# A change to a kernel

A Trainium2 kernel in Tile. Each change is traced through the code before it is run; then its result is given, and at the end why.

## The inputs

The reference program's inputs, by name, type and shape:

~~~text
x: float32 [128, 128, 256]
adj: float32 [128, 128, 128]
L0_gnn_w_se: float32 [3, 256]
L0_gnn_b_se: float32 [3]
L0_gnn_conv1_w: float32 [256, 256, 1]
L0_gnn_bn1_g: float32 [256]
L0_gnn_bn1_b: float32 [256]
L0_gnn_bn1_m: float32 [256]
L0_gnn_bn1_v: float32 [256]
L0_gnn_conv2_w: float32 [256, 256, 17]
L0_gnn_bn2_g: float32 [256]
L0_gnn_bn2_b: float32 [256]
L0_gnn_bn2_m: float32 [256]
L0_gnn_bn2_v: float32 [256]
L0_gnn_w_msg: float32 [256, 256]
L0_gnn_b_msg: float32 [256]
L0_gnn_w_ih: float32 [768, 512]
L0_gnn_b_ih: float32 [768]
L0_gnn_w_hh: float32 [768, 256]
L0_gnn_b_hh: float32 [768]
L1_gnn_W1: float32 [5, 256, 512]
L1_gnn_b1: float32 [5, 512]
L1_gnn_W2: float32 [5, 512, 256]
L1_gnn_b2: float32 [5, 256]
L1_gnn_fusion_w: float32 [5]
~~~

## The kernel

This version passes the check below. Parts that the changes do not touch are left out, as marked.

~~~python
from contextlib import ExitStack
import numpy as np
import concourse.bass as bass
import concourse.tile as tile
from concourse import mybir
from concourse._compat import with_exitstack
FP = mybir.dt.float32
AF = mybir.ActivationFunctionType
ALU = mybir.AluOpType
PSUM = bass.MemoryType.PSUM
DRAM = bass.MemoryType.DRAM
B, N, D = 128, 128, 256
TAPS, PAD = 17, 8
HID = 512
EPS = 1e-5
P = 128
GB = 4
NQ = B // GB
F = 48
OB = F - TAPS + 1
NB = N // OB
BG = P // NB
BQ = BG // GB
NBAT = B // BG
NF = F // 2 - 1
NSLOT = 72
HB = NB // 2 * F
SB = 16
QS = SB // GB
NBLK = B // SB
GROUPS = [list(range(25)), list(range(9)), [0, 9, 10, 11, 12, 13, 14],
          [6, 7, 8, 12, 13, 14], [3, 4, 5, 9, 10, 11]]
NG = len(GROUPS)
SIZES = [len(g) for g in GROUPS]
OFFS = [sum(SIZES[:i]) for i in range(NG)]
NR = sum(SIZES)
NN = 25
RP = 64
WIDE = 32
def _runs():
    out = []
    for g, nodes in enumerate(GROUPS):
        i = 0
        while i < len(nodes):
            j = i
            while j + 1 < len(nodes) and nodes[j + 1] == nodes[j] + 1:
                j += 1
            out.append((OFFS[g] + i, nodes[i], j - i + 1))
            i = j + 1
    return out
# ... lines 51 to 53 left out
    tap = np.zeros((TAPS, NSLOT))
# ... lines 55 to 82 left out
    fwd, inv, tap = _fourier()
# ... lines 84 to 103 left out
        for role, factors in roles.items():
# ... lines 105 to 120 left out
    at, o = {}, 0
    for name, a in parts.items():
        at[name] = (o, o + a.shape[1])
        o += a.shape[1]
    return np.concatenate(list(parts.values()), 1).astype(np.float32), at
CONSTS, CAT = _constants()
VECS = [("bn1_g", 2), ("bn1_b", 2), ("bn1_m", 2), ("bn1_v", 2), ("bn2_g", 2), ("bn2_b", 2),
# ... lines 128 to 132 left out
NVEC = _o
class Lane:
    def __init__(self, programs, ahead=1, weight=1.0):
        self.waiting, self.ahead, self.weight = list(programs), ahead, weight
        self.running = []
        self.done = 0.0
    def fill(self, now):
        while self.waiting and len(self.running) < self.ahead:
            self.running.append([self.waiting.pop(0), now])
        return bool(self.running)
    def first(self):
        return min(self.running, key=lambda r: r[1])
class Order:
    def __init__(self):
        self.now = 0.0
    def run(self, *lanes, until=None):
        for lane in lanes:
            lane.done = 0.0
        while True:
            live = [lane for lane in lanes if lane.fill(self.now)]
            if not live or (until is not None and until not in live):
                return
            live.sort(key=lambda lane: lane.done / lane.weight)
            picks = [(lane, lane.first()) for lane in live]
            lane, r = next((p for p in picks if p[1][1] <= self.now),
                           min(picks, key=lambda p: p[1][1]))
            self.now = max(self.now, r[1])
            step = next(r[0], None)
            if step is None:
                lane.running.remove(r)
                continue
            self.now += step[0]
            lane.done += step[0]
            r[1] = self.now + step[1]
@with_exitstack
def kernel_body(ctx: ExitStack, tc: tile.TileContext, x, adj, consts, vecs, w_se, conv1_w,
# ... lines 169 to 171 left out
    dr = ctx.enter_context(tc.tile_pool(name="dr", bufs=1, space=DRAM))
    cp = ctx.enter_context(tc.tile_pool(name="cp", bufs=1))
    wp = ctx.enter_context(tc.tile_pool(name="wp", bufs=1))
    f2 = ctx.enter_context(tc.tile_pool(name="f2", bufs=2))
    pacc = ctx.enter_context(tc.tile_pool(name="pacc", bufs=4, space=PSUM))
    ptmp = ctx.enter_context(tc.tile_pool(name="ptmp", bufs=4, space=PSUM))
    hTd = [dr.tile([P, 2, 512], FP, name=f"hTd{q}") for q in range(NQ)]
    wfd = dr.tile([NSLOT, D, D], FP, name="wfd")
    yd = [dr.tile([P, F, D], FP, name=f"yd{b}") for b in range(NBAT)]
    x1d = [dr.tile([SB, WIDE, D], FP, name=f"x1d{b}") for b in range(NBLK)]
    cst = cp.tile([P, CONSTS.shape[1]], FP, name="cst")
    nc.scalar.dma_start(out=cst, in_=consts)
    vec = cp.tile([P, NVEC], FP, name="vec")
    nc.scalar.dma_start(out=vec, in_=vecs)
    def c(name):
        a, b = CAT[name]
        return cst[:, a:b]
    def v(name, i=None):
        a, b = VAT[name]
        return vec[:, a:b] if i is None else vec[:, a + i:a + i + 1]
    ident = c("ident")
    fwd, inv = c("fwd"), c("inv")
    def weight(pool, src, shape, pattern, name, eng, **kw):
        t = pool.tile(shape, FP, name=name)
        eng.dma_start(out=t, in_=src.rearrange(pattern, p=P, **kw))
        return t
    c1w = weight(wp, conv1_w, [P, 2, D], "(k p) o -> p k o", "c1w", nc.scalar)
    wse = weight(wp, w_se, [P, 2, 67], "(k p) o -> p k o", "wse", nc.scalar)
    wmsg = weight(wp, w_msg, [P, 2, D], "(k p) o -> p k o", "wmsg", nc.scalar)
    bmsg = cp.tile([P, D], FP, name="bmsg")
    nc.scalar.dma_start(out=bmsg, in_=b_msg.partition_broadcast(P))
    scl, sft = {}, {}
    for bn in ("bn1", "bn2"):
        s = cp.tile([P, 2], FP, name=f"s_{bn}")
        nc.vector.tensor_scalar(s, v(bn + "_v"), EPS, None, op0=ALU.add)
        nc.gpsimd.tensor_tensor(s, s, c("mhalf")[:, :2], ALU.pow)
        nc.vector.tensor_mul(s, s, v(bn + "_g"))
        t = cp.tile([P, 2], FP, name=f"t_{bn}")
        nc.vector.tensor_mul(t, v(bn + "_m"), s)
        nc.vector.tensor_sub(t, v(bn + "_b"), t)
        scl[bn], sft[bn] = s, t
    brz = cp.tile([P, 4], FP, name="brz")
    nc.vector.tensor_add(brz, v("b_ih")[:, 0:4], v("b_hh")[:, 0:4])
    prow = ptmp.tile([P, 4, P], FP, tag="tmp", name="prow")
    for i, a in enumerate((scl["bn1"][:, 0:1], scl["bn1"][:, 1:2], sft["bn1"][:, 0:1],
                           sft["bn1"][:, 1:2])):
        wide = f2.tile([P, P], FP, tag="wide", name=f"wide{i}")
        nc.vector.tensor_copy(wide, a.to_broadcast([P, P]))
        nc.tensor.matmul(prow[:, i], wide, ident, start=True, stop=True)
    brow = cp.tile([P, D], FP, name="brow")
    nc.vector.tensor_copy(brow, prow[:, 2:4].rearrange("p a c -> p (a c)"))
    for k in range(2):
        nc.vector.tensor_mul(c1w[:, k], c1w[:, k], prow[:, 0:2].rearrange("p a c -> p (a c)"))
    wse9 = wp.tile([P, 2, WIDE], FP, name="wse9")
    nc.vector.memset(wse9, 0.0)
    for role in range(3):
        nc.vector.tensor_copy(wse9[:, :, 3 * role:3 * role + 3], wse[:, :, :3])
    pbs = ptmp.tile([P, 512], FP, tag="tmp", name="pbs")
    nc.tensor.matmul(pbs[:, :1], c("sel"), v("b_se"), start=True, stop=True)
    bse = cp.tile([P, 1], FP, name="bse")
    nc.vector.tensor_copy(bse, pbs[:, :1])
    emb = c("emb")
    embb = cp.tile([P, 4], FP, name="embb")
    nc.vector.scalar_tensor_tensor(embb, emb[:, 4:8], bse, emb[:, 8:12],
                                   op0=ALU.mult, op1=ALU.add)
    def layernorm(dst, src, tag):
        st = f2.tile([P, 4, 6], FP, tag=tag + "st", name="st")
        mv = f2.tile([P, 4, 2], FP, tag=tag + "mv", name="mv")
        rs = f2.tile([P, 4], FP, tag=tag + "rs", name="rs")
        for t in range(4):
            nc.vector.bn_stats(st[:, t], src[:, t])
            nc.vector.bn_aggr(mv[:, t], st[:, t])
        nc.vector.tensor_scalar(rs, mv[:, :, 1], EPS, None, op0=ALU.add)
        nc.gpsimd.tensor_tensor(rs, rs, c("mhalf")[:, :4], ALU.pow)
        for t in range(4):
            nc.vector.tensor_scalar(dst[:, t], src[:, t], mv[:, t, 0:1], rs[:, t:t + 1],
                                    op0=ALU.subtract, op1=ALU.mult)
    lab = ExitStack()
    ab = lab.enter_context(tc.tile_pool(name="ab", bufs=2, side="right"))
    xf = lab.enter_context(tc.tile_pool(name="xf", bufs=1, side="right"))
    X = xf.tile([P, 2, F, P], FP, name="X")
    XA, LOADED, A_DONE, B_DONE, G_DONE, C_DONE = {}, set(), set(), set(), {-1}, set()
    def load_x(t, q):
        for j in range(GB):
            nc.sync.dma_start(out=t[j * WIDE:(j + 1) * WIDE],
                              in_=x[q * GB + j].rearrange("(t n) c -> n t c", n=WIDE))
    def load_xa(q):
        LOADED.add(q)
        XA[q] = ab.tile([P, 4, D], FP, tag="xa", name=f"xa{q}", bufs=3)
        load_x(XA[q], q)
    def stage_a(q):
        while q // BQ and q // BQ - 1 not in B_DONE:
            yield 0.0, 1.0
        for n in (q, q + 1):
            if n not in LOADED and n < NQ and n // BQ == q // BQ:
                load_xa(n)
        yield 0.0, 3.0 if q % BQ == 0 else 0.0
        xn = XA.pop(q)
        layernorm(xn, xn, "a")
        yield 0.0, 8.0
        hT = ab.tile([P, 2, 512], FP, tag="hTa", name=f"hTa{q}")
        for cc in range(2):
            ph = ptmp.tile([P, 4, GB, WIDE], FP, tag="tmp", name=f"ph{q}_{cc}")
            for t in range(4):
                nc.tensor.transpose(ph[:, t].rearrange("p j n -> p (j n)"),
                                    xn[:, t, cc * P:(cc + 1) * P], ident)
            nc.scalar.activation(
                hT[:, cc].rearrange("p (j t n) -> p t j n", j=GB, t=4), ph, AF.Relu)
        yield 0.9, 2.5
        nc.gpsimd.dma_start(out=hTd[q], in_=hT)
        h1 = ab.tile([P, GB, D], FP, tag="h1", name=f"h1{q}")
        for h in range(2):
            pc = ptmp.tile([P, 2, D], FP, tag="tmp", name=f"pc{q}_{h}")
            for i in range(2):
                for k in range(2):
                    nc.tensor.matmul(pc[:, i], hT[:, k, (2 * h + i) * N:(2 * h + i + 1) * N],
                                     c1w[:, k], start=(k == 0), stop=(k == 1))
            s = slice(2 * h, 2 * h + 2)
            nc.vector.tensor_tensor(h1[:, s], pc, brow[:, None, :].to_broadcast([P, 2, D]),
                                    ALU.add)
            nc.gpsimd.tensor_scalar(h1[:, s], h1[:, s], 0.0, None, op0=ALU.max)
            yield 1.75, 2.5 * h
        for h in range(2):
            for k in range(2):
                pf = ptmp.tile([P, 2, D], FP, tag="tmp", name=f"pf{q}_{k}_{h}")
                for i in range(2):
                    nc.tensor.matmul(pf[:, i, :F * NB], h1[:, 2 * h + i, k * P:(k + 1) * P],
                                     fwd, start=True, stop=True)
                g0 = (q % BQ * GB + 2 * h) * NB
                dst = X[:, k, :, g0:g0 + 2 * NB].rearrange("p f (g b) -> p f g b", b=NB)
                src = pf[:, :, :F * NB].rearrange("p g (f b) -> p f g b", b=NB)
                if k == 0:
                    nc.vector.tensor_copy(dst, src)
                else:
                    nc.scalar.activation(dst, src, AF.Copy)
            yield 1.3, 0.0
        A_DONE.add(q)
    def load_taps(tw):
        wts = []
        for n in range(4):
            wt = tw.tile([P, 16, D], FP, tag="wt", name=f"wt{n}", bufs=4)
            src = conv2_w.rearrange("(r n i) t o -> n t r i o", r=4, n=4)[n]
            for r in range(4):
                nc.sync.dma_start(out=wt[32 * r:32 * r + 16], in_=src[:16, r])
            nc.sync.dma_start(out=wt[16::32], in_=src[16])
            wts.append(wt)
        return wts
    def tap_weights(tw, wts):
        for n in range(4):
            for m in range(8):
                st = tw.tile([NSLOT, 4, 512], FP, tag="ws", name=f"ws{n}_{m}")
                for r in range(4):
                    pw = pacc.tile([P, 512], FP, tag="acc", name=f"pw{n}_{m}_{r}")
                    rows = slice(32 * r, 32 * r + TAPS)
                    nc.tensor.matmul(
                        pw[:NSLOT], c("tap")[rows],
                        wts[n][rows, 2 * m:2 * m + 2].rearrange("t i o -> t (i o)"),
                        start=True, stop=True)
                    if r == 3:
                        nc.vector.tensor_copy(st[:, r], pw[:NSLOT])
                    else:
                        nc.scalar.activation(st[:, r], pw[:NSLOT], AF.Copy)
                i0 = 16 * n + 2 * m
                nc.gpsimd.dma_start(
                    out=wfd.rearrange("s (r i) o -> s r i o", r=4)[:, :, i0:i0 + 2],
                    in_=st.rearrange("s r (i o) -> s r i o", i=2))
                yield 0.9, 1.2
    def stage_b(bat):
        while not all(q in A_DONE for q in range(bat * BQ, (bat + 1) * BQ)):
            yield 0.0, 0.5
        WF = {}
        def load_w(f):
            w = WF[f] = xf.tile([P, 2, 3, D], FP, tag="wf", name=f"wf{bat}_{f}", bufs=3)
            a, n = (0, 2) if f == 0 else (3 * f - 1, 3)
            for k in range(2):
                nc.sync.dma_start(out=w[:, k, :n],
                                  in_=wfd[a:a + n, k * P:(k + 1) * P].rearrange("s p o -> p s o"))
        XS = {}
        def add_x(f):
            XS[f] = xf.tile([P, 2, P], FP, tag="xs", name=f"xs{bat}_{f}", bufs=3)
            nc.gpsimd.tensor_tensor(XS[f], X[:, :, 2 * f], X[:, :, 2 * f + 1], ALU.add)
        for f in range(2):
            load_w(f)
        add_x(1)
        yield 0.0, 2.0
        late = None
        for f in range(NF + 1):
            if f + 2 <= NF:
                load_w(f + 2)
                add_x(f + 2)
            w = WF.pop(f)
            y = xf.tile([P, 2, D], FP, tag="y", name=f"y{bat}_{f}", bufs=3)
            if f == 0:
                pa = pacc.tile([P, 2, D], FP, tag="acc", name=f"pa{bat}_{f}")
                for s in range(2):
                    for k in range(2):
                        nc.tensor.matmul(pa[:, s], X[:, k, s], w[:, k, s],
                                         start=(k == 0), stop=(k == 1))
                nc.vector.tensor_copy(y, pa)
            else:
                pa = pacc.tile([P, D], FP, tag="acc", name=f"pa{bat}_{f}")
                pb = pacc.tile([P, 2, D], FP, tag="acc", name=f"pb{bat}_{f}")
                xs = XS.pop(f)
                for k in range(2):
                    nc.tensor.matmul(pa, xs[:, k], w[:, k, 0], start=(k == 0), stop=(k == 1))
                for s, part in ((0, 1), (1, 0)):
                    for k in range(2):
                        nc.tensor.matmul(pb[:, s], X[:, k, 2 * f + part], w[:, k, 1 + s],
                                         start=(k == 0), stop=(k == 1))
                pac = f2.tile([P, D], FP, tag="pac", name=f"pac{bat}_{f}")
                nc.scalar.activation(pac, pa, AF.Copy)
                nc.vector.tensor_tensor(y, pac[:, None, :].to_broadcast([P, 2, D]), pb, ALU.add)
            if late is not None:
                nc.gpsimd.dma_start(out=yd[bat][:, 2 * f - 2:2 * f], in_=late)
            late = y
            yield 1.7 if f == 0 else 2.6, 1.0
        nc.gpsimd.dma_start(out=yd[bat][:, F - 2:F], in_=late)
        B_DONE.add(bat)
    IN, X1 = {}, {}
    def load_c(q):
        hT = io.tile([P, 2, 512], FP, tag="hT", name=f"hT{q}")
        nc.sync.dma_start(out=hT, in_=hTd[q])
        ad = io.tile([P, GB, N], FP, tag="adj", name=f"adj{q}")
        nc.sync.dma_start(out=ad, in_=adj[q * GB:(q + 1) * GB].rearrange("b n m -> n b m"))
        IN[q] = [hT, ad]
    def load_c2(q):
        yt = io.tile([HB, 2 * GB, D], FP, tag="yt", name=f"yt{q}")
        x0 = q % BQ * 2 * GB
        nc.sync.dma_start(
            out=yt, in_=yd[q // BQ].rearrange("(x b) f c -> (b f) x c", b=NB // 2)
            [:, x0:x0 + 2 * GB])
        xt = io.tile([P, 4, D], FP, tag="xt", name=f"xt{q}")
        load_x(xt, q)
        IN[q] += [yt, xt]
    def stage_c(q):
        while q - 1 not in G_DONE:
            yield 0.0, 0.5
        if q == 0:
            load_c(0)
            yield 0.0, 4.0
        hT, ad = IN[q][:2]
        if q + 1 < NQ:
            load_c(q + 1)
        pse = ptmp.tile([P, 512], FP, tag="tmp", name=f"pse{q}")
# ... lines 416 to 419 left out
        ef = fr.tile([P, 4, N], FP, tag="r", name=f"ef{q}")
# ... lines 421 to 427 left out
        lr = fr.tile([P, 2, N], FP, tag="lr", name=f"lr{q}")
        nc.gpsimd.tensor_tensor(lr, ef[:, 0::2], ef[:, 1::2], ALU.mult)
        yield 0.5, 0.0
        msgs = []
        for h in range(2):
            pm = ptmp.tile([P, 2, D], FP, tag="tmp", name=f"pm{q}_{h}")
# ... lines 434 to 438 left out
            msg = fr.tile([P, 2, D], FP, tag=f"msg{h}", name=f"msg{q}_{h}")
# ... lines 440 to 443 left out
        pds = [(ptmp, pacc)[i % 2].tile([P, N], FP, tag=("tmp", "acc")[i % 2], name=f"pd{q}_{i}")
               for i in range(GB)]
        pt = ptmp.tile([P, GB, N], FP, tag="tmp", name=f"pt{q}")
        aT = fr.tile([P, GB, N], FP, tag="z", name=f"aT{q}")
# ... lines 448 to 456 left out
        xm = fr.tile([P, 2, 512], FP, tag="xnmp", name=f"xnmp{q}")
        for h in range(2):
            px = ptmp.tile([P, 2, 2, N], FP, tag="tmp", name=f"px{q}_{h}")
# ... lines 460 to 466 left out
        while q // BQ not in B_DONE:
# ... lines 468 to 471 left out
        yt, xt = IN.pop(q)[2:]
        xc = fr.tile([P, 2, 512], FP, tag="xc", name=f"xc{q}")
        for co in range(2):
            pc = pacc.tile([P, 512], FP, tag="acc", name=f"pi{q}_{co}")
# ... lines 476 to 478 left out
            nc.vector.scalar_tensor_tensor(xc[:, co], pc, scl["bn2"][:, co:co + 1], hT[:, co],
                                           op0=ALU.mult, op1=ALU.add)
# ... lines 481 to 485 left out
        go = fr.tile([P, 2, 512], FP, tag="go", name=f"go{q}")
        def gate(ps, col, ih, hh):
            ops = []
            if hh:
                ops += [(whh[:, k, col:col + P], hT[:, k]) for k in range(2)]
            if ih:
                ops += [(wih[:, i, col:col + P], a) for i, a in xin]
            for i, (w, a) in enumerate(ops):
                nc.tensor.matmul(ps, w, a, start=(i == 0), stop=(i == len(ops) - 1))
        for dc in range(2):
            pr = pacc.tile([P, 512], FP, tag="acc", name=f"pr{q}_{dc}")
            gate(pr, dc * P, True, True)
            r = fr.tile([P, 512], FP, tag="r", name=f"r{q}_{dc}")
            nc.scalar.activation(r, pr, AF.Sigmoid, bias=brz[:, dc:dc + 1])
            yield 5.2, 0.0
            ph = pacc.tile([P, 512], FP, tag="acc", name=f"pg{q}_{dc}")
            gate(ph, 2 * D + dc * P, False, True)
            nc.vector.scalar_tensor_tensor(r, ph, v("b_hh", 4 + dc), r, op0=ALU.add, op1=ALU.mult)
            yield 1.75, 0.0
            pn = pacc.tile([P, 512], FP, tag="acc", name=f"pn{q}_{dc}")
# ... lines 506 to 509 left out
            pz = pacc.tile([P, 512], FP, tag="acc", name=f"pz{q}_{dc}")
            gate(pz, D + dc * P, True, True)
            z = fr.tile([P, 512], FP, tag="z", name=f"z{q}_{dc}")
            nc.scalar.activation(z, pz, AF.Sigmoid, bias=brz[:, 2 + dc:3 + dc])
            d = fr.tile([P, 512], FP, tag="d", name=f"d{q}_{dc}")
# ... lines 515 to 523 left out
        for h in range(2):
            po = ptmp.tile([P, 2, D], FP, tag="tmp", name=f"po{q}_{h}")
# ... lines 526 to 544 left out
    S, B1_DONE, P_DONE, Y_DONE = {}, set(), set(), set()
    def setup_1():
        while NBAT - 1 not in B_DONE:
            yield 0.0, 1.0
        lab.close()
        pool = S["pool"] = ctx.enter_context(
            tc.tile_pool(name="l1", bufs=1, side="right", reuse_waits="tile"))
        S["pool2"] = ctx.enter_context(
            tc.tile_pool(name="l2", bufs=2, side="right", reuse_waits="tile"))
        b2s = pool.tile([NG, D], FP, name="b2s")
        nc.sync.dma_start(out=b2s, in_=b2)
        fus = pool.tile([P, NG], FP, name="fus")
        nc.sync.dma_start(out=fus, in_=fusion_w.partition_broadcast(P))
        S["w1"] = weight(pool, W1, [P, 5, 2, HID], "g (k p) o -> p g k o", "w1", nc.sync)
        S["w2"] = weight(pool, W2, [P, 5, 4, D], "g (k p) o -> p g k o", "w2", nc.sync)
        at2 = S["at2"] = [pool.tile([P, SB // 2, 2, RP], FP, name=f"at2{i}") for i in range(2)]
        r4 = S["r4"] = [pool.tile([P, QS, GB, NR], FP, name=f"r4{i}") for i in range(2)]
        S["yz"] = pool.tile([P, 2, SB, RP], FP, name="yz")
        S["b1"] = pool.tile([NN, SB, RP], FP, name="b1")
        for t in (*at2, *r4, S["yz"], S["b1"]):
            nc.gpsimd.memset(t, 0.0)
        yield 0.0, 12.0
        fmx = pool.tile([P, 1], FP, name="fmx")
        nc.vector.reduce_max(fmx, fus, axis=mybir.AxisListType.X)
        nc.vector.tensor_scalar(fus, fus, fmx, None, op0=ALU.subtract)
        nc.scalar.activation(fus, fus, AF.Exp)
        fsm = pool.tile([P, 1], FP, name="fsm")
        nc.vector.reduce_sum(fsm, fus, axis=mybir.AxisListType.X)
        nc.vector.reciprocal(fsm, fsm)
        nc.vector.tensor_scalar(fus, fus, fsm, None, op0=ALU.mult)
        nc.vector.tensor_mul(fus, fus, c("grp"))
        wrow = pool.tile([P, 1], FP, name="wrow")
        nc.vector.reduce_sum(wrow, fus, axis=mybir.AxisListType.X)
        s2w = S["s2w"] = pool.tile([P, 2 * WIDE], FP, name="s2w")
        nc.vector.tensor_scalar(s2w, c("s2"), wrow, None, op0=ALU.mult)
        b2row = S["b2row"] = pool.tile([P, D], FP, name="b2row")
        pb2 = ptmp.tile([P, 512], FP, tag="tmp", name="pb2")
        nc.tensor.matmul(pb2[:, :D], c("grpt")[:NG], b2s, start=True, stop=True)
        nc.vector.tensor_copy(b2row, pb2[:, :D])
        last = NBLK - 1
        X1[last] = S["pool2"].tile([P, QS, D], FP, tag="x1l", name=f"x1_{last}", bufs=1)
        P_DONE.add(-1)
        B1_DONE.add(-1)
        Y_DONE.add(-1)
        yield 0.5, 0.0
    def rows_of_x(blk, wait=True):
        ready = all(q in C_DONE for q in range(blk * QS, (blk + 1) * QS))
        if blk in S or not (wait or ready and blk - 1 in Y_DONE):
            return
        while not (all(q in C_DONE for q in range(blk * QS, (blk + 1) * QS))
                   and blk - 1 in Y_DONE):
            yield 0.0, 0.5
        if blk not in X1:
# ... lines 598 to 600 left out
        x1h = S[blk] = pool2.tile([P, QS, D], FP, tag="x1h", name=f"x1h{blk}", bufs=1)
        layernorm(x1h, X1[blk], "b")
        nc.gpsimd.tensor_scalar(x1h, x1h, 0.0, None, op0=ALU.max)
        yield 0.0, 8.0 if wait else 0.0
    def load_x1(blk):
        X1[blk] = S["pool2"].tile([P, QS, D], FP, tag="x1", name=f"x1_{blk}")
        for j in range(GB):
            nc.sync.dma_start(out=X1[blk][j * WIDE:(j + 1) * WIDE],
                              in_=x1d[blk].rearrange("(q j) n c -> j n q c", j=GB)[j])
    def prepare(blk):
# ... lines 611 to 614 left out
        aj = pool2.tile([NN, SB, NN], FP, tag="aj", name=f"aj{blk}")
        nc.sync.dma_start(out=aj, in_=adj[blk * SB:(blk + 1) * SB, :NN, :NN]
                          .rearrange("b n m -> n b m"))
        if blk not in X1 and all(q in C_DONE for q in range(blk * QS, (blk + 1) * QS)):
# ... lines 619 to 624 left out
        dg = pool2.tile([NN, SB, NG], FP, tag="dg", name=f"dg{blk}")
# ... lines 626 to 629 left out
        pa = ptmp.tile([P, SB // 2, RP], FP, tag="tmp", name=f"pa{blk}")
# ... lines 631 to 633 left out
        ac = pool.tile([P, SB // 2, RP], FP, tag="ac", name=f"ac{blk}")
        nc.vector.tensor_mul(ac, pa, c("same")[:, None, :].to_broadcast([P, SB // 2, RP]))
        pdg = ptmp.tile([P, SB // 2, 2, NG], FP, tag="tmp", name=f"pdg{blk}")
        nc.tensor.matmul(pdg.rearrange("p a s g -> p (a s g)"), c("et")[:NN],
                         dg.rearrange("n b g -> n (b g)"), start=True, stop=True)
        dsel = pool.tile([P, SB // 2, 2 * NG], FP, tag="dsel", name=f"dsel{blk}")
        nc.vector.tensor_mul(dsel, pdg.rearrange("p a s g -> p a (s g)"),
                             c("sgrp")[:, None, :].to_broadcast([P, SB // 2, 2 * NG]))
        dm = pool.tile([P, SB // 2], FP, tag="dm", name=f"dm{blk}")
        zo = pool.tile([P, SB // 2], FP, tag="zo", name=f"zo{blk}")
# ... lines 644 to 646 left out
        nc.gpsimd.tensor_tensor(dm, dm, c("mhalf"), ALU.pow)
        nc.gpsimd.tensor_mul(zo, zo, dm)
        nc.gpsimd.tensor_sub(dm, dm, zo)
        yield 2.0, 3.0
        yield from rows_of_x(blk, wait=False)
        dd = pool.tile([P, SB // 2, RP], FP, tag="dd", name=f"dd{blk}")
        nc.vector.tensor_mul(dd, c("diag")[:, None, :].to_broadcast([P, SB // 2, RP]),
# ... lines 654 to 656 left out
        pg = ptmp.tile([P, SB // 2, RP], FP, tag="tmp", name=f"pg{blk}")
# ... lines 658 to 662 left out
        pr4 = ptmp.tile([P, QS, 2, RP], FP, tag="tmp", name=f"pr4{blk}")
# ... lines 664 to 671 left out
    def block(blk):
        while not (blk in P_DONE and blk - 1 in B1_DONE):
# ... lines 674 to 677 left out
        for q in range(QS):
            py = ptmp.tile([P, 2, GB, NR], FP, tag="tmp", name=f"py{blk}_{q}")
# ... lines 680 to 686 left out
        hs = {}
        def first(g):
            n, o = SIZES[g], OFFS[g]
            hh = hs[g] = pool.tile([P, 4, SB, n], FP, tag="hh", name=f"hh{blk}_{g}", bufs=2)
            for m in range(4):
                ph = pacc.tile([P, SB, n], FP, tag="acc", name=f"ph1{blk}_{g}_{m}")
                for k in range(2):
                    nc.tensor.matmul(ph, w1[:, g, k, m * P:(m + 1) * P],
                                     yz[:, k, :, o:o + n], start=(k == 0), stop=(k == 1))
                nc.scalar.activation(hh[:, m], ph, AF.Relu, bias=v("b1", g * 4 + m))
        def second(g):
            n, o = SIZES[g], OFFS[g]
            for cc in range(2):
                pz = pacc.tile([P, SB, n], FP, tag="acc", name=f"pz1{blk}_{g}_{cc}")
                for m in range(4):
                    nc.tensor.matmul(pz, w2[:, g, m, cc * P:(cc + 1) * P], hs[g][:, m],
                                     start=(m == 0), stop=(m == 3))
                nc.vector.tensor_copy(yz[:, cc, :, o:o + n], pz)
# ... lines 705 to 711 left out
        zts = {}
        def turn(q):
            pz = ptmp.tile([P, 2, D], FP, tag="tmp", name=f"pzt{blk}_{q}")
            for a in range(2):
                for cc in range(2):
                    b0 = q * GB + 2 * a
                    nc.tensor.transpose(
                        pz[:, a, cc * P:(cc + 1) * P],
                        yz[:, cc, b0:b0 + 2, :].rearrange("p s r -> p (s r)"), ident)
            zt = zts[q] = pool.tile([P, 2, D], FP, tag="zt", name=f"zt{blk}_{q}", bufs=4)
            nc.scalar.activation(zt, pz, AF.Copy)
        def gather(q):
            zt = zts[q]
            pg2 = ptmp.tile([P, 2, D], FP, tag="tmp", name=f"pg2{blk}_{q}")
            for a in range(2):
                nc.tensor.matmul(pg2[:, a], at2[:, 2 * q + a].rearrange("p s r -> p (s r)"),
                                 zt[:, a], start=True, stop=True)
            nc.vector.tensor_tensor(zt, pg2, b2row[:, None, :].to_broadcast([P, 2, D]), ALU.add)
            nc.scalar.activation(zt, zt, AF.Relu)
        def fuse(q):
            zt = zts.pop(q)
            pf = ptmp.tile([P, D], FP, tag="tmp", name=f"pfu{blk}_{q}")
            for a in range(2):
                nc.tensor.matmul(pf[a * 2 * WIDE:(a + 1) * 2 * WIDE], s2w, zt[:, a],
                                 start=True, stop=True)
            nc.vector.tensor_add(x1[:, q], x1[:, q], pf)
        for q in range(QS):
            turn(q)
            yield 0.45, 0.2
        for q in range(QS):
            gather(q)
            yield 0.9, 0.2
        B1_DONE.add(blk)
        for q in range(QS):
            fuse(q)
            yield 0.5, 0.0 if q < QS - 1 else 1.0
# ... lines 748 to 751 left out
    order = Order()
    with tc.tile_pool(name="tw", bufs=2) as tw:
        load_xa(0)
        load_xa(1)
        taps = load_taps(tw)
        order.run(Lane([stage_a(q) for q in range(BQ)], ahead=2), Lane([tap_weights(tw, taps)]))
    wg = ctx.enter_context(tc.tile_pool(name="wg", bufs=1, reuse_waits="tile"))
    io = ctx.enter_context(tc.tile_pool(name="io", bufs=2, reuse_waits="tile"))
    fr = ctx.enter_context(tc.tile_pool(name="fr", bufs=1, reuse_waits="tile"))
    wih = weight(wg, w_ih, [P, 4, 3 * D], "(k p) o -> p k o", "wih", nc.scalar)
    whh = weight(wg, w_hh, [P, 2, 3 * D], "(k p) o -> p k o", "whh", nc.scalar)
    first, second = [stage_b(0)], [setup_1()]
    for bat in range(1, NBAT):
        first += [stage_a(q) for q in range(bat * BQ, (bat + 1) * BQ)] + [stage_b(bat)]
    for blk in range(NBLK):
        second += [prepare(blk), block(blk)]
    groups = Lane([stage_c(q) for q in range(NQ)], ahead=2)
    side = Lane(first, ahead=2, weight=0.5)
    order.run(groups, side, until=side)
    order.run(groups, Lane(second, ahead=2, weight=0.4))
def _columns(a):
    return a.reshape(-1, P).T
def kernel(**inputs):
    import concourse.bacc as _bacc
    from concourse.bass_utils import run_bass_kernel_spmd as _run
    i0 = {k[len("L0_gnn_"):]: np.asarray(a) for k, a in inputs.items() if k.startswith("L0_gnn_")}
    i1 = {k[len("L1_gnn_"):]: np.asarray(a) for k, a in inputs.items() if k.startswith("L1_gnn_")}
    w_se = np.zeros((D, 67), np.float32)
    vecs = np.zeros((P, NVEC), np.float32)
    for n, _ in VECS:
        a, b = VAT[n]
        if n == "b_se":
            for k in (0, 32, 64):
                vecs[k:k + 3, a] = i0[n]
                w_se[:, k:k + 3] = i0["w_se"].T
        else:
            vecs[:, a:b] = _columns((i0[n] if n in i0 else i1[n]).reshape(-1))
    arrays = {
        "x": np.asarray(inputs["x"]), "adj": np.asarray(inputs["adj"]), "consts": CONSTS,
        "vecs": vecs, "w_se": w_se, "conv1_w": i0["conv1_w"][:, :, 0].T,
        "conv2_w": i0["conv2_w"].transpose(1, 2, 0), "w_msg": i0["w_msg"].T, "b_msg": i0["b_msg"],
# ... lines 793 to 797 left out
    args = [nc.dram_tensor(k, a.shape, mybir.dt.from_np(a.dtype), kind="ExternalInput").ap()
            for k, a in arrays.items()]
    args.append(nc.dram_tensor("out", (B, N, D), FP, kind="ExternalOutput").ap())
# ... lines 801 to 805 left out
~~~

## The check

Each version is built for the chip and then run in the instruction-level simulator with its race detector on. The run must end, and the outputs must be finite and agree with the reference within bounds. A version can fail by a data race, a semaphore race, a deadlock, NaN or inf, wrong values, a read of memory that it has not written, or a refusal by the build. The simulator fills memory that was never written with NaN and refuses most reads of bytes that still belong to an earlier tile. Tile gives a tile its slot at its first write; tiles of one tag take their slots in the order in which the code first writes them, while other ready work may be reordered; a deadlock over slots is found when the kernel is built. The race detector takes semaphore waits and drains, with what follows from them, as order. Queue order serves between TensorE's matmuls and transposes, except in the row-tile case below; on another engine it does not order a compute instruction's write after an earlier compute instruction's read, whatever the distance. It also counts as data races, when nothing orders them, two engines on one PSUM bank and 32-partition quadrant, reads included; two matmuls from different row tiles of one tiling mode into one bank and quadrant; and two Pool instructions in which different Q7 cores both read or both write the same 16 partitions, the cores being counted from each operand's start partition. A wait on an engine's compute instruction covers its earlier compute instructions. Most reads of SBUF or PSUM bytes last written under another tensor's name are refused, padding included.

## Change 1, to the kernel above

~~~diff
--- before.py
+++ after.py
@@ -24,6 +24,8 @@
 NBAT = B // BG
 NF = F // 2 - 1
 NSLOT = 72
+NPART = 8
+CQ, CR = D // 4, D // 16
 HB = NB // 2 * F
 SB = 16
 QS = SB // GB
@@ -172,11 +174,14 @@
     dr = ctx.enter_context(tc.tile_pool(name="dr", bufs=1, space=DRAM))
     cp = ctx.enter_context(tc.tile_pool(name="cp", bufs=1))
     wp = ctx.enter_context(tc.tile_pool(name="wp", bufs=1))
+    io = ctx.enter_context(tc.tile_pool(name="io", bufs=2))
+    fr = ctx.enter_context(tc.tile_pool(name="fr", bufs=1))
     f2 = ctx.enter_context(tc.tile_pool(name="f2", bufs=2))
     pacc = ctx.enter_context(tc.tile_pool(name="pacc", bufs=4, space=PSUM))
     ptmp = ctx.enter_context(tc.tile_pool(name="ptmp", bufs=4, space=PSUM))
     hTd = [dr.tile([P, 2, 512], FP, name=f"hTd{q}") for q in range(NQ)]
-    wfd = dr.tile([NSLOT, D, D], FP, name="wfd")
+    wfd = dr.tile([P, NPART, NSLOT, CQ], FP, name="wfd")
+    xmd = [dr.tile([P, 2, 512], FP, name=f"xmd{q}") for q in range(BQ)]
     yd = [dr.tile([P, F, D], FP, name=f"yd{b}") for b in range(NBAT)]
     x1d = [dr.tile([SB, WIDE, D], FP, name=f"x1d{b}") for b in range(NBLK)]
     cst = cp.tile([P, CONSTS.shape[1]], FP, name="cst")
@@ -196,44 +201,16 @@
         eng.dma_start(out=t, in_=src.rearrange(pattern, p=P, **kw))
         return t
     c1w = weight(wp, conv1_w, [P, 2, D], "(k p) o -> p k o", "c1w", nc.scalar)
-    wse = weight(wp, w_se, [P, 2, 67], "(k p) o -> p k o", "wse", nc.scalar)
+    wse = weight(wp, w_se, [P, 2, 3], "(k p) o -> p k o", "wse", nc.scalar)
     wmsg = weight(wp, w_msg, [P, 2, D], "(k p) o -> p k o", "wmsg", nc.scalar)
     bmsg = cp.tile([P, D], FP, name="bmsg")
     nc.scalar.dma_start(out=bmsg, in_=b_msg.partition_broadcast(P))
     scl, sft = {}, {}
-    for bn in ("bn1", "bn2"):
-        s = cp.tile([P, 2], FP, name=f"s_{bn}")
-        nc.vector.tensor_scalar(s, v(bn + "_v"), EPS, None, op0=ALU.add)
-        nc.gpsimd.tensor_tensor(s, s, c("mhalf")[:, :2], ALU.pow)
-        nc.vector.tensor_mul(s, s, v(bn + "_g"))
-        t = cp.tile([P, 2], FP, name=f"t_{bn}")
-        nc.vector.tensor_mul(t, v(bn + "_m"), s)
-        nc.vector.tensor_sub(t, v(bn + "_b"), t)
-        scl[bn], sft[bn] = s, t
     brz = cp.tile([P, 4], FP, name="brz")
-    nc.vector.tensor_add(brz, v("b_ih")[:, 0:4], v("b_hh")[:, 0:4])
-    prow = ptmp.tile([P, 4, P], FP, tag="tmp", name="prow")
-    for i, a in enumerate((scl["bn1"][:, 0:1], scl["bn1"][:, 1:2], sft["bn1"][:, 0:1],
-                           sft["bn1"][:, 1:2])):
-        wide = f2.tile([P, P], FP, tag="wide", name=f"wide{i}")
-        nc.vector.tensor_copy(wide, a.to_broadcast([P, P]))
-        nc.tensor.matmul(prow[:, i], wide, ident, start=True, stop=True)
     brow = cp.tile([P, D], FP, name="brow")
-    nc.vector.tensor_copy(brow, prow[:, 2:4].rearrange("p a c -> p (a c)"))
-    for k in range(2):
-        nc.vector.tensor_mul(c1w[:, k], c1w[:, k], prow[:, 0:2].rearrange("p a c -> p (a c)"))
     wse9 = wp.tile([P, 2, WIDE], FP, name="wse9")
-    nc.vector.memset(wse9, 0.0)
-    for role in range(3):
-        nc.vector.tensor_copy(wse9[:, :, 3 * role:3 * role + 3], wse[:, :, :3])
-    pbs = ptmp.tile([P, 512], FP, tag="tmp", name="pbs")
-    nc.tensor.matmul(pbs[:, :1], c("sel"), v("b_se"), start=True, stop=True)
-    bse = cp.tile([P, 1], FP, name="bse")
-    nc.vector.tensor_copy(bse, pbs[:, :1])
+    embb = cp.tile([P, 4], FP, name="embb")
     emb = c("emb")
-    embb = cp.tile([P, 4], FP, name="embb")
-    nc.vector.scalar_tensor_tensor(embb, emb[:, 4:8], bse, emb[:, 8:12],
-                                   op0=ALU.mult, op1=ALU.add)
     def layernorm(dst, src, tag):
         st = f2.tile([P, 4, 6], FP, tag=tag + "st", name="st")
         mv = f2.tile([P, 4, 2], FP, tag=tag + "mv", name="mv")
@@ -246,9 +223,40 @@
         for t in range(4):
             nc.vector.tensor_scalar(dst[:, t], src[:, t], mv[:, t, 0:1], rs[:, t:t + 1],
                                     op0=ALU.subtract, op1=ALU.mult)
+    def fold():
+        for bn in ("bn1", "bn2"):
+            s = cp.tile([P, 2], FP, name=f"s_{bn}")
+            nc.vector.tensor_scalar(s, v(bn + "_v"), EPS, None, op0=ALU.add)
+            nc.gpsimd.tensor_tensor(s, s, c("mhalf")[:, :2], ALU.pow)
+            nc.vector.tensor_mul(s, s, v(bn + "_g"))
+            t = cp.tile([P, 2], FP, name=f"t_{bn}")
+            nc.vector.tensor_mul(t, v(bn + "_m"), s)
+            nc.vector.tensor_sub(t, v(bn + "_b"), t)
+            scl[bn], sft[bn] = s, t
+        nc.vector.tensor_add(brz, v("b_ih")[:, 0:4], v("b_hh")[:, 0:4])
+        prow = ptmp.tile([P, 4, P], FP, tag="tmp", name="prow")
+        for i, a in enumerate((scl["bn1"][:, 0:1], scl["bn1"][:, 1:2], sft["bn1"][:, 0:1],
+                               sft["bn1"][:, 1:2])):
+            wide = f2.tile([P, P], FP, tag="wide", name=f"wide{i}")
+            nc.vector.tensor_copy(wide, a.to_broadcast([P, P]))
+            nc.tensor.matmul(prow[:, i], wide, ident, start=True, stop=True)
+        nc.vector.tensor_copy(brow, prow[:, 2:4].rearrange("p a c -> p (a c)"))
+        for k in range(2):
+            nc.vector.tensor_mul(c1w[:, k], c1w[:, k], prow[:, 0:2].rearrange("p a c -> p (a c)"))
+        nc.vector.memset(wse9, 0.0)
+        for role in range(3):
+            nc.vector.tensor_copy(wse9[:, :, 3 * role:3 * role + 3], wse[:, :, :3])
+        pbs = ptmp.tile([P, 512], FP, tag="tmp", name="pbs")
+        nc.tensor.matmul(pbs[:, :1], c("sel"), v("b_se"), start=True, stop=True)
+        bse = cp.tile([P, 1], FP, name="bse")
+        nc.vector.tensor_copy(bse, pbs[:, :1])
+        nc.vector.scalar_tensor_tensor(embb, emb[:, 4:8], bse, emb[:, 8:12],
+                                       op0=ALU.mult, op1=ALU.add)
+        yield 1.5, 0.0
     lab = ExitStack()
     ab = lab.enter_context(tc.tile_pool(name="ab", bufs=2, side="right"))
     xf = lab.enter_context(tc.tile_pool(name="xf", bufs=1, side="right"))
+    LATE = {}
     X = xf.tile([P, 2, F, P], FP, name="X")
     XA, LOADED, A_DONE, B_DONE, G_DONE, C_DONE = {}, set(), set(), set(), {-1}, set()
     def load_x(t, q):
@@ -306,50 +314,66 @@
                     nc.scalar.activation(dst, src, AF.Copy)
             yield 1.3, 0.0
         A_DONE.add(q)
-    def load_taps(tw):
+    def tap_weights():
+        mid = ExitStack()
+        tw = mid.enter_context(tc.tile_pool(name="tw", bufs=2))
         wts = []
-        for n in range(4):
-            wt = tw.tile([P, 16, D], FP, tag="wt", name=f"wt{n}", bufs=4)
-            src = conv2_w.rearrange("(r n i) t o -> n t r i o", r=4, n=4)[n]
+        def load(n):
+            wt = tw.tile([P, CR, P], FP, tag="wt", name=f"wt{n}", bufs=3)
             for r in range(4):
-                nc.sync.dma_start(out=wt[32 * r:32 * r + 16], in_=src[:16, r])
-            nc.sync.dma_start(out=wt[16::32], in_=src[16])
+                nc.sync.dma_start(out=wt[32 * r:32 * r + 16], in_=conv2_w[n, r, :16])
+            nc.sync.dma_start(out=wt[16::32], in_=conv2_w[n, :, 16])
             wts.append(wt)
-        return wts
-    def tap_weights(tw, wts):
-        for n in range(4):
-            for m in range(8):
-                st = tw.tile([NSLOT, 4, 512], FP, tag="ws", name=f"ws{n}_{m}")
+        for n in range(3):
+            load(n)
+        yield 0.0, 4.0
+        for n in range(NPART):
+            ws = tw.tile([P, NSLOT, CQ], FP, tag="ws", name=f"ws{n}")
+            for c0, c1 in ((0, 6), (6, 11), (11, 16)):
+                pws = [pacc.tile([P, c1 - c0, NSLOT], FP, tag="acc", name=f"pw{n}_{c0}_{r}")
+                       for r in range(4)]
+                for i in range(c0, c1):
+                    for r in range(4):
+                        rows = slice(32 * r, 32 * r + TAPS)
+                        nc.tensor.matmul(pws[r][:, i - c0], wts[n][rows, i], c("tap")[rows],
+                                         start=True, stop=True)
                 for r in range(4):
-                    pw = pacc.tile([P, 512], FP, tag="acc", name=f"pw{n}_{m}_{r}")
-                    rows = slice(32 * r, 32 * r + TAPS)
-                    nc.tensor.matmul(
-                        pw[:NSLOT], c("tap")[rows],
-                        wts[n][rows, 2 * m:2 * m + 2].rearrange("t i o -> t (i o)"),
-                        start=True, stop=True)
-                    if r == 3:
-                        nc.vector.tensor_copy(st[:, r], pw[:NSLOT])
+                    dst = ws[:, :, r * CR + c0:r * CR + c1].rearrange("p s c -> p c s")
+                    if r == 1:
+                        nc.vector.tensor_copy(dst, pws[r])
                     else:
-                        nc.scalar.activation(st[:, r], pw[:NSLOT], AF.Copy)
-                i0 = 16 * n + 2 * m
-                nc.gpsimd.dma_start(
-                    out=wfd.rearrange("s (r i) o -> s r i o", r=4)[:, :, i0:i0 + 2],
-                    in_=st.rearrange("s r (i o) -> s r i o", i=2))
-                yield 0.9, 1.2
+                        nc.scalar.activation(dst, pws[r], AF.Copy)
+                yield 1.3, 1.5
+            nc.gpsimd.dma_start(out=wfd[:, n], in_=ws)
+            if n + 3 < NPART:
+                load(n + 3)
+        mid.close()
+        wg = ctx.enter_context(tc.tile_pool(name="wg", bufs=1, reuse_waits="tile"))
+        LATE["wih"] = weight(wg, w_ih, [P, 4, 3 * D], "(k p) o -> p k o", "wih", nc.sync)
+        LATE["whh"] = weight(wg, w_hh, [P, 2, 3 * D], "(k p) o -> p k o", "whh", nc.sync)
+        LATE["io"] = ctx.enter_context(tc.tile_pool(name="io2", bufs=2, reuse_waits="tile"))
+        LATE["xf"] = lab.enter_context(
+            tc.tile_pool(name="xw", bufs=3, side="right", reuse_waits="tile"))
     def stage_b(bat):
         while not all(q in A_DONE for q in range(bat * BQ, (bat + 1) * BQ)):
             yield 0.0, 0.5
-        WF = {}
+        while "xf" not in LATE:
+            yield 0.0, 0.5
+        if bat == 0:
+            yield 0.0, 12.0
+        WF, xf = {}, LATE["xf"]
         def load_w(f):
-            w = WF[f] = xf.tile([P, 2, 3, D], FP, tag="wf", name=f"wf{bat}_{f}", bufs=3)
+            w = WF[f] = xf.tile([P, NPART, 3, CQ], FP, tag="wf", name=f"wf{bat}_{f}")
             a, n = (0, 2) if f == 0 else (3 * f - 1, 3)
-            for k in range(2):
-                nc.sync.dma_start(out=w[:, k, :n],
-                                  in_=wfd[a:a + n, k * P:(k + 1) * P].rearrange("s p o -> p s o"))
+            nc.sync.dma_start(out=w[:, :, :n], in_=wfd[:, :, a:a + n])
         XS = {}
         def add_x(f):
-            XS[f] = xf.tile([P, 2, P], FP, tag="xs", name=f"xs{bat}_{f}", bufs=3)
+            XS[f] = xf.tile([P, 2, P], FP, tag="xs", name=f"xs{bat}_{f}")
             nc.gpsimd.tensor_tensor(XS[f], X[:, :, 2 * f], X[:, :, 2 * f + 1], ALU.add)
+        def product(ps, xk, f, s):
+            for k in range(2):
+                nc.tensor.matmul(ps.rearrange("p (o c) -> p o c", c=CQ), xk(k),
+                                 WF[f][:, 4 * k:4 * k + 4, s], start=(k == 0), stop=(k == 1))
         for f in range(2):
             load_w(f)
         add_x(1)
@@ -359,25 +383,19 @@
             if f + 2 <= NF:
                 load_w(f + 2)
                 add_x(f + 2)
-            w = WF.pop(f)
-            y = xf.tile([P, 2, D], FP, tag="y", name=f"y{bat}_{f}", bufs=3)
+            y = xf.tile([P, 2, D], FP, tag="y", name=f"y{bat}_{f}")
             if f == 0:
                 pa = pacc.tile([P, 2, D], FP, tag="acc", name=f"pa{bat}_{f}")
                 for s in range(2):
-                    for k in range(2):
-                        nc.tensor.matmul(pa[:, s], X[:, k, s], w[:, k, s],
-                                         start=(k == 0), stop=(k == 1))
+                    product(pa[:, s], lambda k: X[:, k, s], f, s)
                 nc.vector.tensor_copy(y, pa)
             else:
                 pa = pacc.tile([P, D], FP, tag="acc", name=f"pa{bat}_{f}")
                 pb = pacc.tile([P, 2, D], FP, tag="acc", name=f"pb{bat}_{f}")
                 xs = XS.pop(f)
-                for k in range(2):
-                    nc.tensor.matmul(pa, xs[:, k], w[:, k, 0], start=(k == 0), stop=(k == 1))
+                product(pa, lambda k: xs[:, k], f, 0)
                 for s, part in ((0, 1), (1, 0)):
-                    for k in range(2):
-                        nc.tensor.matmul(pb[:, s], X[:, k, 2 * f + part], w[:, k, 1 + s],
-                                         start=(k == 0), stop=(k == 1))
+                    product(pb[:, s], lambda k: X[:, k, 2 * f + part], f, 1 + s)
                 pac = f2.tile([P, D], FP, tag="pac", name=f"pac{bat}_{f}")
                 nc.scalar.activation(pac, pa, AF.Copy)
                 nc.vector.tensor_tensor(y, pac[:, None, :].to_broadcast([P, 2, D]), pb, ALU.add)
@@ -387,31 +405,27 @@
             yield 1.7 if f == 0 else 2.6, 1.0
         nc.gpsimd.dma_start(out=yd[bat][:, F - 2:F], in_=late)
         B_DONE.add(bat)
-    IN, X1 = {}, {}
+    IN, X1, N_DONE = {}, {}, set()
     def load_c(q):
         hT = io.tile([P, 2, 512], FP, tag="hT", name=f"hT{q}")
         nc.sync.dma_start(out=hT, in_=hTd[q])
-        ad = io.tile([P, GB, N], FP, tag="adj", name=f"adj{q}")
-        nc.sync.dma_start(out=ad, in_=adj[q * GB:(q + 1) * GB].rearrange("b n m -> n b m"))
+        if q in N_DONE:
+            ad = fr.tile([P, 2, 512], FP, tag="xnmp", name=f"xms{q}")
+            nc.sync.dma_start(out=ad, in_=xmd[q])
+        else:
+            ad = io.tile([P, GB, N], FP, tag="adj", name=f"adj{q}")
+            nc.sync.dma_start(out=ad, in_=adj[q * GB:(q + 1) * GB].rearrange("b n m -> n b m"))
         IN[q] = [hT, ad]
     def load_c2(q):
-        yt = io.tile([HB, 2 * GB, D], FP, tag="yt", name=f"yt{q}")
+        yt = LATE["io"].tile([HB, 2 * GB, D], FP, tag="yt", name=f"yt{q}")
         x0 = q % BQ * 2 * GB
         nc.sync.dma_start(
             out=yt, in_=yd[q // BQ].rearrange("(x b) f c -> (b f) x c", b=NB // 2)
             [:, x0:x0 + 2 * GB])
-        xt = io.tile([P, 4, D], FP, tag="xt", name=f"xt{q}")
+        xt = LATE["io"].tile([P, 4, D], FP, tag="xt", name=f"xt{q}")
         load_x(xt, q)
         IN[q] += [yt, xt]
-    def stage_c(q):
-        while q - 1 not in G_DONE:
-            yield 0.0, 0.5
-        if q == 0:
-            load_c(0)
-            yield 0.0, 4.0
-        hT, ad = IN[q][:2]
-        if q + 1 < NQ:
-            load_c(q + 1)
+    def neighbours(q, hT, ad, xm):
         pse = ptmp.tile([P, 512], FP, tag="tmp", name=f"pse{q}")
         for k in range(2):
             for j in range(GB):
@@ -426,7 +440,7 @@
                 nc.scalar.activation(ef[:, i], pse[:, :N], AF.Identity, scale=emb[:, i:i + 1],
                                      bias=embb[:, i:i + 1])
         lr = fr.tile([P, 2, N], FP, tag="lr", name=f"lr{q}")
-        nc.gpsimd.tensor_tensor(lr, ef[:, 0::2], ef[:, 1::2], ALU.mult)
+        nc.vector.tensor_tensor(lr, ef[:, 0::2], ef[:, 1::2], ALU.mult)
         yield 0.5, 0.0
         msgs = []
         for h in range(2):
@@ -454,7 +468,6 @@
             nc.scalar.activation(aT[:, j], pds[j], AF.Exp)
         nc.vector.tensor_mul(aT, aT, pt)
         yield 0.9, 3.0
-        xm = fr.tile([P, 2, 512], FP, tag="xnmp", name=f"xnmp{q}")
         for h in range(2):
             px = ptmp.tile([P, 2, 2, N], FP, tag="tmp", name=f"px{q}_{h}")
             for i in range(2):
@@ -464,6 +477,36 @@
             nc.vector.tensor_copy(xm[:, :, h * 256:(h + 1) * 256],
                                   px.rearrange("p d i n -> p d (i n)"))
             yield 0.9, 0.0
+    def early(q):
+        while q not in A_DONE:
+            yield 0.0, 0.5
+        if q == 0:
+            load_c(0)
+            yield 0.0, 6.0
+        hT, ad = IN.pop(q)
+        if q + 1 < BQ and q + 1 in A_DONE:
+            load_c(q + 1)
+        xm = fr.tile([P, 2, 512], FP, tag="xnmp", name=f"xnmp{q}")
+        yield from neighbours(q, hT, ad, xm)
+        nc.gpsimd.dma_start(out=xmd[q], in_=xm)
+        if q + 1 < BQ and q + 1 not in IN:
+            while q + 1 not in A_DONE:
+                yield 0.0, 0.5
+            load_c(q + 1)
+            yield 0.0, 6.0
+        N_DONE.add(q)
+    def stage_c(q):
+        while q - 1 not in G_DONE:
+            yield 0.0, 0.5
+        if q == 0:
+            load_c(0)
+            yield 0.0, 4.0
+        hT, xm = IN[q][:2]
+        if q + 1 < NQ:
+            load_c(q + 1)
+        if q >= BQ:
+            ad, xm = xm, fr.tile([P, 2, 512], FP, tag="xnmp", name=f"xnmp{q}")
+            yield from neighbours(q, hT, ad, xm)
         while q // BQ not in B_DONE:
             yield 0.0, 1.0
         if len(IN[q]) == 2:
@@ -483,6 +526,7 @@
         if q + 1 < NQ and (q + 1) // BQ in B_DONE:
             load_c2(q + 1)
         xin = [(2, xm[:, 0]), (3, xm[:, 1]), (0, xc[:, 0]), (1, xc[:, 1])]
+        wih, whh = LATE["wih"], LATE["whh"]
         go = fr.tile([P, 2, 512], FP, tag="go", name=f"go{q}")
         def gate(ps, col, ih, hh):
             ops = []
@@ -750,17 +794,10 @@
                 out=out[blk * SB:(blk + 1) * SB, :WIDE].rearrange("(q j) n c -> j n q c", j=GB)[j],
                 in_=x1[j * WIDE:(j + 1) * WIDE])
     order = Order()
-    with tc.tile_pool(name="tw", bufs=2) as tw:
-        load_xa(0)
-        load_xa(1)
-        taps = load_taps(tw)
-        order.run(Lane([stage_a(q) for q in range(BQ)], ahead=2), Lane([tap_weights(tw, taps)]))
-    wg = ctx.enter_context(tc.tile_pool(name="wg", bufs=1, reuse_waits="tile"))
-    io = ctx.enter_context(tc.tile_pool(name="io", bufs=2, reuse_waits="tile"))
-    fr = ctx.enter_context(tc.tile_pool(name="fr", bufs=1, reuse_waits="tile"))
-    wih = weight(wg, w_ih, [P, 4, 3 * D], "(k p) o -> p k o", "wih", nc.scalar)
-    whh = weight(wg, w_hh, [P, 2, 3 * D], "(k p) o -> p k o", "whh", nc.scalar)
-    first, second = [stage_b(0)], [setup_1()]
+    load_xa(0)
+    order.run(Lane([stage_a(q) for q in range(BQ)] + [stage_b(0)], ahead=2),
+              Lane([fold(), tap_weights()] + [early(q) for q in range(BQ)]))
+    first, second = [], [setup_1()]
     for bat in range(1, NBAT):
         first += [stage_a(q) for q in range(bat * BQ, (bat + 1) * BQ)] + [stage_b(bat)]
     for blk in range(NBLK):
@@ -776,20 +813,18 @@
     from concourse.bass_utils import run_bass_kernel_spmd as _run
     i0 = {k[len("L0_gnn_"):]: np.asarray(a) for k, a in inputs.items() if k.startswith("L0_gnn_")}
     i1 = {k[len("L1_gnn_"):]: np.asarray(a) for k, a in inputs.items() if k.startswith("L1_gnn_")}
-    w_se = np.zeros((D, 67), np.float32)
     vecs = np.zeros((P, NVEC), np.float32)
     for n, _ in VECS:
         a, b = VAT[n]
         if n == "b_se":
-            for k in (0, 32, 64):
-                vecs[k:k + 3, a] = i0[n]
-                w_se[:, k:k + 3] = i0["w_se"].T
+            vecs[:3, a] = i0[n]
         else:
             vecs[:, a:b] = _columns((i0[n] if n in i0 else i1[n]).reshape(-1))
     arrays = {
         "x": np.asarray(inputs["x"]), "adj": np.asarray(inputs["adj"]), "consts": CONSTS,
-        "vecs": vecs, "w_se": w_se, "conv1_w": i0["conv1_w"][:, :, 0].T,
-        "conv2_w": i0["conv2_w"].transpose(1, 2, 0), "w_msg": i0["w_msg"].T, "b_msg": i0["b_msg"],
+        "vecs": vecs, "w_se": i0["w_se"].T, "conv1_w": i0["conv1_w"][:, :, 0].T,
+        "conv2_w": i0["conv2_w"].reshape(4, 4, CR, 2, P, TAPS).transpose(3, 0, 1, 5, 2, 4)
+        .reshape(NPART, 4, TAPS, CR, P), "w_msg": i0["w_msg"].T, "b_msg": i0["b_msg"],
         "w_ih": i0["w_ih"].T, "w_hh": i0["w_hh"].T, "W1": i1["W1"], "W2": i1["W2"],
         "b2": i1["b2"], "fusion_w": i1["fusion_w"],
     }
~~~

### Trace

1. The hunks in order.
   - Constants: NPART=8, CQ=64, CR=16.
   - Pools: `io` and `fr` open before `f2`. `wfd` becomes `[128,8,72,64]`. `xmd`, eight DRAM tiles, is new.
   - `wse` shrinks to 3 columns. The setup arithmetic moves into the generator `fold()`.
   - `tap_weights`: own pool `tw`, `wt` bufs=3, `ws` `[P,72,64]`, four `acc` banks at a time. It then opens `wg`, `io2` and `xw`.
   - `stage_b`: `wf` `[P,8,3,64]`, `product()`, tiles from `xw`.
   - `load_c` may load `xms{q}` into tag `xnmp` (bufs=1). `load_c2` uses `io2`.
   - `neighbours` is split out, and `lr` moves to VectorE. `early(q)` writes `xmd[q]`. `stage_c` reads it for q<8.
   - Driver: two lanes. Host: `w_se`, `b_se` and `conv2_w` are laid out anew.

2. Does `stage_a` read `brow` or the scaled `c1w` before `fold` writes them in program order? At now=0 the first lane runs `stage_a(0)`, which loads `xa1` and sleeps to 3.0. `stage_a(1)` loads `xa2`, yields 0, then normalises and sleeps to 8.0. The first lane's earliest time is now 3.0>0, so `fold` at 0.0 is picked and its whole body is issued, ending with `yield 1.5, 0.0`. The transposes and `c1w` matmuls follow at 3.0 or later. `layernorm` needs only `cst`. `embb`, `wse9` and `scl` are read later still. Closed by the single yield at the end of `fold`.

3. Is the host layout consistent? Output channel o=64a+16r+cr and input i=128k+p. `transpose(3,0,1,5,2,4)` gives (k,a,r,t,cr,p), and the reshape makes n=4k+a. `load(n)` puts taps 0..15 on partitions 32r..32r+15 and tap 16 on `wt[16::32]`, that is 16, 48, 80 and 112. The matmul reads rows 32r..32r+16, all written. Its output is [128 inputs, 72 slots], copied to `ws[:, :, r*16+c0:r*16+c1]`; the ranges 0-6, 6-11, 11-16 cover 16 columns, so all 64 are filled. `product` takes `WF[f][:, 4k:4k+4, s]`, which is a=0..3 by 64 columns for half k. The result column is 64a+c, which agrees.

4. PSUM in `tap_weights`: a tile is at most 6*72*4=1728 bytes, within one 2048-byte bank. Different row tiles r write `pws[r]`, four separate tiles, hence four banks. Each matmul has `start=True`; the Trainium skill's PSUM page states that this clears bits over the bank and not data, and nothing accumulates across columns i, so the earlier columns survive. When a slot passes to another r, the new matmul waits for the ScalarE or VectorE copy, which itself waited for the old matmuls. That orders the two row tiles.

5. `wt` slots: three are loaded, and at the end of part 0 `load(3)` takes wt0's slot after its matmuls. A middle trip, n=4, loads 7; n=5..7 load nothing. `ws` alternates over two slots. Closed.

6. `wfd` before its reads: all eight `wfd[:, n]` stores are issued before `LATE["xf"]` is set, and `stage_b` spins on that key. f=0 loads slots 0-1 and reads s=0,1. f=23 loads slots 68..70 by 3*23-1=68 with n=3, inside 72. The third column of f=0's tile is never read. `WF` entries are no longer popped, but a tile's release follows its accessors, as with `hs` in `block`.

7. Space: the main phase holds the same tiles as before, only divided among `io`, `io2`, `xf` and `xw`. In the tap phase `tw` takes 3*8192+2*18432=61440 bytes, against 43008 for `wg`+`io2` and 27648 for `xw` that replace it. That phase is therefore below the main one. `xw` may lie over old `tw` bytes; it carries `reuse_waits="tile"`, as `wg` and `io2` do.

8. Pool nesting: `tw` closes before `wg` and `io2` open on the left; `xw` is the last entered in `lab`, and `lab.close()` comes after all of `B_DONE`. Closed.

9. `early`: each trip waits for `A_DONE`, so `hTd[q]` has been stored. It pops `IN[q]`, loads q+1 once (either before or after, guarded by `q + 1 not in IN`), and adds q to `N_DONE`. At q=7 nothing is loaded ahead, so `IN` ends empty. `stage_c(0)` then finds 0 in `N_DONE` and loads `xms0` from `xmd[0]`. `stage_c(7)` calls `load_c(8)`, which takes `adj`. `stage_c(8)` swaps `ad, xm` with the right side evaluated first.

10. Does `xnmp` with one slot deadlock? In `stage_c(0)`, `load_c(1)` asks for `xms1` while `xms0` is still to be read by the gates, and `load_c2(0)`, also on sync, is written after it. Were sync issued strictly as written, the `xms1` load would wait on gates that need `yt0`, queued behind it: a cycle. But a tile takes its slot at its first write, and tiles of one tag keep their order; other ready work may be reordered. The `yt0` and `xt0` loads use other tags and do not depend on `xms1`, so they can go ahead. Gates 0 need `hT0`, `xms0`, `xc0` and the weights, none of which waits for `xms1`. The chain xms0, xms1, ..., xms7, xnmp8 has no back edge. Closed on that rule, with some risk left in the schedule.

11. PSUM tags shared by `early`, `stage_a` and `stage_b`: the same programs already interleaved across lanes as `stage_c` and `side`. `tap_weights` takes its four `acc` tiles within one step, and `stage_b` and `early` come after it. No new hold across a yield shows.

12. `lr` on VectorE has two SBUF inputs from one tile, starting at partition 0: legal. `wih`/`whh` are local to `stage_c` from `LATE`, set before the first order ends.

13. `b_se` now fills only rows 0..2. `c("sel")` is built in left-out lines of `_constants`, so whether it reads rows 32 or 64 cannot be settled; `wse9` takes only `wse[:, :, :3]`.

14. Forecast: no printed line yields a fault. The riskiest new access is the `xms{q+1}` load into the single `xnmp` slot, closed by the slot being given at first write and by `yt`/`xt` not depending on it. Next comes the unseen `sel`. A pass is expected; a slot deadlock is the most likely failure.

Verdict before the run: it passes the check (chance of passing: 71 in 100).

### Result

The version deadlocked.

~~~text
DeadlockException: Deadlock detected!
Tile xms1_2525 (needed by I-2526, InstDMACopy from kernel.py::414) is waiting for a slot of tag 'xnmp' of pool 'fr' (bufs=1); all of that tag's slots are held by xms0_2472.
If the tiles on a line above must be live at the same time, raise bufs= for their tag or give some of them another tag.
  line 836, in kernel: with tile.TileContext(nc) as tc:
~~~

## Trying a fix

Step 10 describes this cycle: xms1_2525, written by I-2526 at line 414, waits for the one slot of 'xnmp' in 'fr', held by xms0_2472 until gates 0, whose yt0 load stands behind it on nc.sync. The repair loads xms{q} just before xin, when every reader of its predecessor is written.

~~~diff
--- before.py
+++ after.py
@@ -411,6 +411,5 @@
         nc.sync.dma_start(out=hT, in_=hTd[q])
         if q in N_DONE:
-            ad = fr.tile([P, 2, 512], FP, tag="xnmp", name=f"xms{q}")
-            nc.sync.dma_start(out=ad, in_=xmd[q])
+            ad = None
         else:
             ad = io.tile([P, GB, N], FP, tag="adj", name=f"adj{q}")
@@ -526,4 +525,7 @@
         if q + 1 < NQ and (q + 1) // BQ in B_DONE:
             load_c2(q + 1)
+        if q < BQ:
+            xm = fr.tile([P, 2, 512], FP, tag="xnmp", name=f"xms{q}")
+            nc.sync.dma_start(out=xm, in_=xmd[q])
         xin = [(2, xm[:, 0]), (3, xm[:, 1]), (0, xc[:, 0]), (1, xc[:, 1])]
         wih, whh = LATE["wih"], LATE["whh"]
~~~

For q > 0, xms{q} now waits for its slot only for the gates of q-1, written before it, and yt{q} and xt{q} stand ahead of it on nc.sync. No tile or byte is added, and early and q >= 8 keep their order. The deadlock stopped the build, so a race or a wrong value may still be hidden; the left-out uses of 'xnmp' and the unseen sel remain small risks. Chance of passing: 77 in 100.

The patched version deadlocked.

~~~text
DeadlockException: Deadlock detected!
Tile xt2_2816 (needed by I-2817, InstDMACopy from kernel.py::264) is waiting for a slot of tag 'xt' of pool 'io2' (bufs=2); all of that tag's slots are held by xt0_2525, xt1_2581.
If the tiles on a line above must be live at the same time, raise bufs= for their tag or give some of them another tag.
  line 838, in kernel: with tile.TileContext(nc) as tc:
~~~

### A second try, on top of the first

The first cause held: the wait of xms1 on 'xnmp' is gone, and a fault behind it shows. I-2817, line 264 in load_x, writes xt2_2816 and waits for xt0_2525 or xt1_2581. stage_c(1) calls load_c2(2); the readers of xt0 are likely in the left-out tail of stage_c(0). Change 1 took neighbours and its yields out of stage_c for q < BQ, so stage_c(1), freed by G_DONE, likely reaches that load and gates 1 before that tail is traced. The tail's matmuls then queue behind gates 1, which need xms1, loaded on nc.sync after xt2: a cycle. The first patch put xms1 there. Moving it alone would leave xt2 written before the tail. Waiting for C_DONE of q - 1 puts the whole tail first.

~~~diff
--- before.py
+++ after.py
@@ -507,5 +507,5 @@
             ad, xm = xm, fr.tile([P, 2, 512], FP, tag="xnmp", name=f"xnmp{q}")
             yield from neighbours(q, hT, ad, xm)
-        while q // BQ not in B_DONE:
+        while q // BQ not in B_DONE or (q > 0 and q - 1 not in C_DONE):
             yield 0.0, 1.0
         if len(IN[q]) == 2:
~~~

load_c2(q + 1), xms{q}, the gates and go{q} now all follow the finished stage_c(q - 1), so their slot waits point backwards. Both programs run in one lane with ahead=2, so the tail can finish meanwhile. The risk is that C_DONE is added in left-out lines: added early it cures nothing, added elsewhere it never ends. A race or wrong values that the deadlocks hid could also show. Chance of passing: 76 in 100.

The patched version passed the check.

The run confirms that both deadlocks are gone; the patched version was not run on a chip. It cures the fault but likely adds more order than needed: the wait also binds `q >= BQ`, where `stage_c` still runs `neighbours` with its yields, and the one-group prefetch of `xmd` is given up. "a fault behind it shows" is not shown: change 1 loaded `xms1` before `xt2`; the first patch reversed them. Loading `xms{q}` above `load_c2(q + 1)` is untested. The second try guessed at the left-out tail.

## Why change 1 failed

A tile takes its slot at its first write, by the check's text, so a first write that stands before the old tile's last read must not hold back, on its queue, a load which that read needs. Before the change the tile prefetched there was `ad` from `io`, with `bufs=2`, and `xm` was first written in the group that consumed it. One slot of `xnmp` therefore sufficed.

The second deadlock has the same rule, and the first patch had a part in it. It placed the load of a group's own `xms` behind `load_c2(q + 1)` on `nc.sync`. The gates of that group then depended on a load standing behind one that waits for a slot of `xt`. Likely that slot is freed only by the left-out tail of the group before, whose TensorE work would be traced after those gates. With `q - 1 in C_DONE` required first, the tail likely comes ahead of both.

On a chip. The build stops while the instructions are being ordered, so no program exists and nothing reaches a chip.

The trace in hindsight. Step 10 wrote down the cycle and then dismissed it: "The chain xms0, xms1, ..., xms7, xnmp8 has no back edge." It assumed that the loads of `yt0` and `xt0` would move ahead of a sync load that stands before them and cannot get its slot. The permission to reorder other ready work does not promise that.

The printed code showed the hazard before the run. `load_c(q + 1)` precedes every use of `xm` by the gates, both tiles carry tag `xnmp`, and its pool `fr` has `bufs=1`, while `hT` and `adj`, prefetched by the same call, sit in `io` with `bufs=2`.

Step 14 took over the closure, though it ranked a slot deadlock as the likeliest failure. The first try then checked the new place of the `xms` load against the readers of `xnmp` alone. It did not ask what the load now standing ahead of it on `nc.sync`, `load_c2(q + 1)`, could itself be waiting for.

To carry over. When a change moves a prefetched load into another tag, count that tag's slots: with `bufs=n`, check whether the first write of the n-th tile after the current one precedes the current tile's last read in the code. Under `tc.manual_schedule()`, as in this kernel, if it does, and that read needs a load that stands later on the same queue, do not count on reordering to break the wait. When such a load is moved, check also the slot waits of the loads that then stand ahead of it on its queue.
